# A change to a kernel

A Trainium2 kernel in raw Bass. Each change is traced through the code before it is run; then its result is given, and at the end why.

## The inputs

From the reference program:

~~~python
kernel_name = 'mk_gnn_ffn_d2_gnn_r16_1f936d'
~~~

The reference program's inputs, by name, type and shape:

~~~text
x: float32 [625, 512]
src: int32 [20000]
dst: int32 [20000]
L0_gnn_W_conv: float32 [512, 128]
L0_gnn_b_conv: float32 [128]
L0_gnn_W_lin: float32 [128, 512]
L0_gnn_b_lin: float32 [512]
L0_ffn_Wa: float32 [3, 160, 160]
L0_ffn_ba: float32 [3, 160]
L0_ffn_Ws: float32 [3, 160, 160]
L0_ffn_bs: float32 [3, 160]
L1_gnn_W: float32 [3, 512, 512]
L1_gnn_b: float32 [3, 512]
L1_ffn_Wr: float32 [15, 512]
L1_ffn_br: float32 [15]
L1_ffn_W1: float32 [16, 512, 2048]
L1_ffn_b1: float32 [16, 2048]
L1_ffn_W2: float32 [16, 2048, 512]
L1_ffn_b2: float32 [16, 512]
~~~

## The kernel

This version passes the check below. Parts that the changes do not touch are left out, as marked.

~~~python
from contextlib import ExitStack
import numpy as np
import concourse.bass as bass
from concourse import mybir
F32 = mybir.dt.float32
BF16 = mybir.dt.bfloat16
F16 = mybir.dt.float16
I32 = mybir.dt.int32
U32 = mybir.dt.uint32
ALU = mybir.AluOpType
ACT = mybir.ActivationFunctionType
AX = mybir.AxisListType
N_NODES, DIM, N_EDGES = 625, 512, 20000
NCH = 5
NC = N_NODES // NCH
KD = DIM // 128
HALF = (N_NODES + 1) // 2
NPAD = 2 * HALF
HALVES = ((0, HALF), (HALF, N_NODES))
EPS = 1e-5
RING = 4
GROUP = RING * NC
EG = N_EDGES // GROUP
# ... lines 24 to 28 left out
GM, GT = 128, GE - 128
CASES = 4
# ... lines 31 to 33 left out
NE, HID = 16, 2048
MH = HID // 128
SA, SB_ = 64, 32
ROWS = SA + SB_
FIXED = 2
MORE = (N_NODES - 1) // SA
# ... lines 40 to 46 stand in the diff
        ctx.enter_context(nc.allow_non_contiguous_dma(reason="small bias columns"))
        def sb(name, shape, dt=F32):
            return ctx.enter_context(nc.sbuf_tensor(name, shape, dt))
        def sem(name):
            return ctx.enter_context(nc.semaphore(name))
        w1_sb = [sb(f"w1_{b}", [128, KD, HID]) for b in range(2)]
        w2_sb = [sb(f"w2_{b}", [128, MH, DIM]) for b in range(2)]
        xs = sb("xs", [128, NCH, DIM])
        xn = sb("xn", [128, NCH, DIM])
        XT = sb("XT", [128, 4 * NPAD])
        H = sb("H", [128, NCH * DIM])
        FB = sb("FB", [128, 4 * NPAD])
        C = sb("C", [128, NCH, NPAD])
        G = sb("G", [128, KD * DIM])
        ident = sb("ident", [128, 128])
# ... lines 62 to 67 left out
        iota = sb("iota", [128, NPAD], F16)
# ... lines 69 to 81 left out
        small = sb("small", [128, 760])
        ranges = sb("ranges", [1, 3, NCH], I32)
        npairs_t = sb("npairs_t", [1, 1], I32)
        home = small[:, 728:744]
        thr = small[:, 640:656]
# ... lines 87 to 92 stand in the diff
        assert RING * (SW + DW) // 2 <= 1512
        loops = G[:, 0:NCH * NC].bitcast(BF16)
        ident16 = loops[0:NC, GROUP:GROUP + NC]
        wconv = H[:, 1880:1880 + DIM].rearrange("p (k n) -> p k n", k=KD)
# ... lines 97 to 122 left out
        fold = FB[:, DIM:DIM + 16]
        lgT = FB[:, 640:640 + N_NODES]
        wr_nat = XT[0:15, 1280:1280 + DIM]
        h_sb = H[:, 0:3 * DIM].rearrange("p (t n) -> p t n", t=3)
        xT = [H[:, 1536 + b * KD * SA:1536 + (b + 1) * KD * SA].rearrange("p (k s) -> p k s", k=KD) for b in range(2)]
# ... lines 128 to 145 stand in the diff
            names = " ".join(f"d{i}" for i in range(len(dims)))
            if len(dims) > 1:
                v = v.rearrange(f"p ({names}) -> p {names}", **{f"d{i}": d for i, d in enumerate(dims)})
            return v
        leaf = sv(150, NCH, NE)
        keys = sv(716, NCH)
        oh16 = small[:, 230:230 + NCH * NE // 2].bitcast(BF16).rearrange("p (c e) -> p c e", e=NE)
        s_edges, s_x, s_wconv, s_blin, s_cols = (sem(n) for n in ("edges_in", "x_in", "wconv_in", "blin_in", "cols_in"))
        s_wlin, s_ffnw, s_win, s_gw, s_bg2 = (sem(n) for n in ("wlin_in", "ffnw_in", "win_in", "gnnw_in", "bg2_in"))
        s_w1 = [sem(f"w1_in{b}") for b in range(2)]
        s_w2 = [[sem(f"w2_in{b}_{q}") for q in range(4)] for b in range(2)]
        s_iota, s_ident, s_rev, s_ones, s_loops, s_winz = (sem(n) for n in
            ("iota_ready", "ident_ready", "rev_ready", "ones_ready", "loops_ready", "win_cleared"))
        s_pool = sem("pool_chain")
        s_wz = sem("ffn_weights_cleared")
        s_dve = sem("dve_chain")
        s_var, s_std, s_ln = sem("var_ready"), sem("std_ready"), sem("layernorm_ready")
        s_tp, s_tpc = sem("transposed"), sem("transposed_copied")
        s_h0, s_h0c = sem("h0_ready"), sem("h0_copied")
        s_onehot, s_used = sem("onehot_ready"), sem("onehot_used")
        s_er, s_mm, s_ecol, s_mmrow, s_range = (sem(n) for n in ("edge_floats", "group_min_max", "edge_columns", "min_max_rows", "ranges_ready"))
        s_near, s_dhot, s_go = sem("square_distances"), sem("target_onehot_ready"), sem("group_start")
        s_blk, s_h0s = sem("block_counted"), sem("h0_scaled")
        s_sq, s_disc, s_ct, s_turned, s_A = (sem(n) for n in
            ("sqrt_degree_ready", "inverse_ready", "block_scaled", "block_turned", "adjacency_ready"))
        s_agg0, s_agg0c, s_lin, s_x1 = sem("agg0_ready"), sem("agg0_copied"), sem("lin_ready"), sem("x1_ready")
# ... lines 172 to 178 stand in the diff
        s_lg, s_oh, s_rank, s_table = (sem(n) for n in ("logits", "onehot16", "ranks", "table_ready"))
# ... lines 180 to 193 stand in the diff
        def rows16(n):
            return ((0, n // 16 * 16), (n // 16 * 16, n))
        n_ffnw = [0]
        @block.sync
        def _(sp):
            for i, e in enumerate((src, dst)):
                sp.dma_start(ei[:, i, :], e.rearrange("(g e) -> g e", e=GROUP)).then_inc(s_edges, 16)
            xv = x.rearrange("(c p) d -> p c d", p=NC)
            for a, b in rows16(NC):
                sp.dma_start(xs[a:b, :, :], xv[a:b]).then_inc(s_x, 16)
            sp.dma_start(wconv, Wconv.rearrange("(k p) n -> p k n", p=128)).then_inc(s_wconv, 16)
            sp.wait_ge(s_wz, 1)
            sp.dma_start(bconv_c[:, :], bconv.rearrange("(p a) -> p a", a=1)).then_inc(s_cols, 16)
            for l in range(2):
                sp.dma_start(bg_c[:, l, :], bg[l, :].rearrange("(k p) -> p k", p=128)).then_inc(s_cols, 16)
            sp.dma_start(br_b[0:NC, :], br.rearrange("(a n) -> a n", a=1).to_broadcast([NC, 15])).then_inc(s_cols, 16)
# ... lines 210 to 228 left out
            sp.wait_ge(s_winz, 1)
            for q, (w, b) in enumerate(((Wa, ba), (Ws, bs))):
                for s in range(2):
                    for f0, i0 in ((0, 0), (2, 35)):
                        for f in range(2):
                            r = 2 * (f0 + f) + s
                            sp.dma_start(win[r:r + 1, 2 * q + s, :], w[0, :, i0 + f:i0 + f + 1].rearrange("o a -> a o")).then_inc(s_win, 16)
                    sp.dma_start(win[8 + s:9 + s, 2 * q + s, :], b[0:1, :]).then_inc(s_win, 16)
            for b in range(2):
                for k in range(KD):
                    sp.dma_start(w1_sb[b][:, k, :], W1[b, k * 128:(k + 1) * 128, :]).then_inc(s_w1[b], 16)
                for q in range(4):
                    sp.dma_start(w2_sb[b][:, 4 * q:4 * q + 4, :],
                                 W2[b, q * DIM:(q + 1) * DIM, :].rearrange("(p m) n -> p m n", p=128)).then_inc(s_w2[b][q], 16)
            sp.wait_ge(s_blk, NCH)
            sp.dma_start(blin_b[0:NC, :], blin.rearrange("(a n) -> a n", a=1).to_broadcast([NC, DIM])).then_inc(s_blin, 16)
            sp.wait_ge(s_h0, 2)
            sp.dma_start(wlin, Wlin).then_inc(s_wlin, 16)
            sp.wait_ge(s_y3, 3)
            for l in range(3):
                if l:
                    sp.wait_ge(s_gh, NCH * l)
                sp.dma_start(Gw, Wg[l].rearrange("(k p) n -> p k n", p=128)).then_inc(s_gw, 16)
                if l == 0:
# ... lines 253 to 259 stand in the diff
                for b in range(2):
                    done = 2 * p + b + 1
                    e = sp.value_load(tab[0:1, bass.ds(done + 1, 1)], min_val=0, max_val=NE - 1)
                    for k in range(KD):
                        if k < KD - 1:
                            sp.wait_ge(s_w1u, (done - 1) * (KD - 1) + k + 1)
                        else:
                            sp.wait_ge(s_h, done * 2)
                        sp.dma_start(w1_sb[b][:, k, :], W1[bass.ds(e, 1), k * 128:(k + 1) * 128, :].rearrange("a p n -> (a p) n")).then_inc(s_w1[b], 16)
                    for q in range(4):
# ... lines 270 to 280 stand in the diff
            def link(ins):
                n[0] += 1
                ins.then_inc(s_pool, 1)
                pool.wait_ge(s_pool, n[0])
            nc.gpsimd.iota(iota_i[:, :], pattern=[[1, NPAD]], base=0, channel_multiplier=0).then_inc(s_iota, 1)
            nc.gpsimd.iota(part_i, pattern=[[0, 1]], base=0, channel_multiplier=1)
            nc.gpsimd.iota(rev_i, pattern=[[0, NCH * 4], [-1, 16]], base=16, channel_multiplier=0).then_inc(s_rev, 1)
# ... lines 288 to 297 left out
            nc.gpsimd.memset(S[:, :, NPAD:SW], 1.0).then_inc(s_ones, 1)
            link(nc.gpsimd.memset(loops[:, :], 0.0))
            nc.gpsimd.affine_select(out=ident16, in_=ident16, compare_op=ALU.not_equal, fill=1.0, base=0,
                                    pattern=[[-1, NC]], channel_multiplier=1).then_inc(s_loops, 1)
            nc.gpsimd.memset(G[:, 1024:1024 + 4 * GE], 0.0).then_inc(s_winz, 1)
            pool.wait_ge(s_blk, NCH)
# ... lines 304 to 309 stand in the diff
            def sqrt_var(batches=ALL_CHUNKS):
                for first, end in batches:
                    batch_no[0] += 1
                    act.wait_ge(s_var, batch_no[0])
                    nc.scalar.activation(rstd[0:NC, first:end], rstd[0:NC, first:end], ACT.Sqrt).then_inc(s_std, 1)
            tp_no = [0]
            def copy_chunk(c, bank):
                tp_no[0] += 1
                act.wait_ge(s_tp, tp_no[0])
                nc.scalar.activation(XTn[:, :, c * NC:(c + 1) * NC], P[:, bank, 0:KD * NC].rearrange("p (k n) -> p k n", k=KD),
                                     ACT.Copy).then_inc(s_tpc, 1)
# ... lines 321 to 326 left out
            def target_onehots(t):
# ... lines 328 to 331 left out
                with act.Fori(0, length) as u:
                    act.wait_ge(s_dhot, (base + u) * ACT_D + ACT_D)
                    act.sem_inc(s_go, 1)
# ... lines 335 to 402 left out
            nc.scalar.activation(lgT[:, 0:4 * NC], P[:, 7, 0:4 * NC], ACT.Copy).then_inc(s_lgc, 1)
            copy_chunk(4, 6)
            nc.scalar.activation(rstd[0:1, 0:1], ones[0:1, 0:1], ACT.Gelu)
            act.sem_inc(s_ycp, 1)
            act.wait_ge(s_table, 1)
            last = act.value_load(npairs_t[0:1, 0:1], min_val=NE // 2 - 1, max_val=MAX_PAIRS - 1)
            def tile_out(p, b, end=False):
                i = 2 * p + b
                more = end and b == 0
                act.wait_ge(s_bTc, i + 1)
# ... lines 413 to 419 left out
                if more:
                    act.wait_ge(s_hTB, 1)
                    for m in range(MH):
                        c = 4 * (m % 4) + m // 4
# ... lines 424 to 435 stand in the diff
            for b in range(2):
                tile_out(last, b, end=True)
        @block.tensor
        def _(pe):
# ... lines 440 to 444 left out
            for i in range(2):
                for j in range(RING):
                    at = (i * RING + j) * EG
# ... lines 448 to 450 left out
            for i in range(2):
                mm = nc.tensor.matmul(P[0:1, 7, i * EG:(i + 1) * EG], stats[0:EG, 0, i:i + 1], ident[0:EG, 0:EG], start=True, stop=True)
            mm.then_inc(s_mmrow, 1)
# ... lines 454 to 488 left out
            def conv_chunk(c, bank, at):
                pe.wait_ge(s_tpc, c + 1)
                for k in range(KD):
                    mm = nc.tensor.matmul(P[0:NC, bank, at:at + 128], XTn[:, k, c * NC:(c + 1) * NC],
# ... lines 493 to 498 left out
            for k in range(5):
                bank, at = (6, k * 128) if k < 4 else (7, 128)
# ... lines 501 to 529 left out
            for c in range(NCH):
                for i, (a, b) in enumerate(HALVES):
                    mm = nc.tensor.matmul(P[:, 2 + i, 0:b - a], h0[0:NC, c, :], C[0:NC, c, a:b], start=(c == 0), stop=(c == NCH - 1))
# ... lines 533 to 548 left out
            for g in range(4 * NT):
# ... lines 550 to 557 left out
                if layer == 0:
                    w = win[:, t, 0:GM] if t < CASES else win_tail.rearrange("p c n -> p (c n)")
                    mm = nc.tensor.matmul(bank, w, fT[:, a:b], start=True, stop=True)
                elif t < CASES:
                    tail = slice(t * GT, (t + 1) * GT)
                    nc.tensor.matmul(bank, wmid[:, t // 2, :], ffn_features(0, t)[:, a:b], start=True, stop=False)
                    mm = nc.tensor.matmul(bank, wmid[tail, 2, :], ffn_features(0, CASES)[tail, a:b], start=False, stop=True)
                else:
                    nc.tensor.matmul(bank, wmid[:, 4, :], ffn_features(0, CASES)[:, a:b], start=True, stop=False, skip_group_check=True)
                    for c in range(CASES):
                        mm = nc.tensor.matmul(P[c * GT:(c + 1) * GT, g % 8, 0:b - a], wmid[:, 3, c * GT:(c + 1) * GT],
                                              ffn_features(0, c)[:, a:b], start=False, stop=True, skip_group_check=True)
                mm.then_inc(s_fm, 1)
            for h, (a, b) in enumerate(HALVES):
# ... lines 572 to 574 left out
                for t in range(NT):
                    mm = nc.tensor.matmul(P[0:2 * CASES, 4 + h, 0:b - a], w3_T[:, t, :], ffn_features(1, t)[:, a:b],
# ... lines 577 to 586 left out
            def gnn_h(l, first=False):
                pe.wait_ge(s_gw, 16 * (l + 1))
                for c in range(NCH):
                    if first:
                        pe.wait_ge(s_tpc, NCH + c + 1)
                    for k in range(KD):
                        if not first and c == 0 and k in (0, KD - 1):
                            pe.wait_ge(s_gac, l * (2 * KD) - (2 if k == 0 else 0))
                        mm = nc.tensor.matmul(P[0:NC, c, :], XTn[:, k, c * NC:(c + 1) * NC], Gw[:, k, :], start=(k == 0), stop=(k == KD - 1))
                    mm.then_inc(s_gh, 1)
            gnn_h(0, first=True)
            with pe.Fori(0, 2) as l:
                for g in range(2 * KD):
                    m, (a, b) = g // 2, HALVES[g % 2]
                    for c in range(NCH):
                        if g == 0:
                            pe.wait_ge(s_ghc, l * NCH + c + 1)
                        mm = nc.tensor.matmul(P[:, (5 + g) % 8, 0:b - a], Hn[0:NC, c, m * 128:(m + 1) * 128], C[0:NC, c, a:b],
# ... lines 605 to 607 left out
            for t in range(NCH):
                for c in range(NCH):
                    if t == 0:
                        pe.wait_ge(s_ghc, 2 * NCH + c + 1)
                    mm = nc.tensor.matmul(P[0:NC, (5 + t) % 8, :], C[0:NC, c, t * NC:(t + 1) * NC], Hn[0:NC, c, :],
                                          start=(c == 0), stop=(c == NCH - 1))
                mm.then_inc(s_ga, 1)
            def logits(bank, a, b):
                for k in range(KD):
                    mm = nc.tensor.matmul(P[32 * k:32 * (k + 1), bank, 0:b - a], wr_T[:, k, :], XTn[:, k, a:b], start=True, stop=True)
# ... lines 618 to 620 left out
            for c in range(4):
                pe.wait_ge(s_ln, 3 * NCH + c + 1)
# ... lines 623 to 625 left out
            pe.wait_ge(s_ln, 4 * NCH)
# ... lines 627 to 639 left out
            for j in range(NCH):
                mm = nc.tensor.matmul(P[:, 6, (j + 1) * NE:(NCH + 1) * NE], ones16[0:NC, :],
                                      oh16[0:NC, j:j + 1, :].to_broadcast([NC, NCH - j, NE]), start=False, stop=(j == NCH - 1), skip_group_check=True)
            mm.then_inc(s_rank, 1)
            pe.wait_ge(s_b1, 16)
# ... lines 645 to 684 stand in the diff
                w1b = w1_sb[b][:, :, :].rearrange("p k (q n) -> p k q n", q=4)
                def first_a(h, k):
                    for g in range(2):
                        mm = nc.tensor.matmul(P[g * SA:(g + 1) * SA, h, :], xT[b][:, k, :], w1a[:, k, h, g],
                                              start=(k == 0), stop=(k == KD - 1))
                    if k == KD - 1:
                        mm.then_inc(s_h, 1)
                    elif h == 1:
                        mm.then_inc(s_w1u, 1)
                def first_b(k):
                    for g in range(4):
                        mm = nc.tensor.matmul(P[g * SB_:(g + 1) * SB_, 2, :], xTB[:, k, :], w1b[:, k, g],
                                              start=(k == 0), stop=(k == KD - 1))
                    if k == KD - 1:
                        mm.then_inc(s_hB, 1)
                def turn(to, h):
                    for j in range(4):
                        t = nc.tensor.transpose(P[:, to, j * 128:(j + 1) * 128], h_sb[:, h, j * 128:(j + 1) * 128], ident[:, :])
                    return t
                for k in range(KD):
# ... lines 705 to 711 stand in the diff
                        first_b(k)
# ... lines 713 to 732 stand in the diff
                            mm = nc.tensor.matmul(P[g * SA:(g + 1) * SA, 7, 0:256], hT[:, m, :], w2_sb[b][:, m, g * 256:(g + 1) * 256],
# ... lines 734 to 763 stand in the diff
                    mm.then_inc(s_l2B, 1)
# ... lines 765 to 785 stand in the diff
            def link(ins):
                n[0] += 1
                ins.then_inc(s_dve, 1)
                dve.wait_ge(s_dve, n[0])
            tt, ts, stt = nc.vector.tensor_tensor, nc.vector.tensor_scalar, nc.vector.scalar_tensor_tensor
            dve.wait_ge(s_edges, 32)
            link(nc.vector.tensor_copy(er, ei))
            dve.sem_inc(s_er, 1)
            nc.vector.tensor_reduce(stats[0:EG, 0, 0:1], er[:, 1, :], AX.X, ALU.min)
            nc.vector.tensor_reduce(stats[0:EG, 0, 1:2], er[:, 1, :], AX.X, ALU.max).then_inc(s_mm, 1)
# ... lines 796 to 804 left out
            first = iota[0:1, 0:NCH * NC].rearrange("p (t n) -> p t n", n=NC)[:, :, 0:1].to_broadcast([1, NCH, EG])
# ... lines 806 to 821 left out
            link(ts(cnt, cnt, 1.0, None, ALU.max))
            dve.wait_ge(s_ones, 3)
            link(nc.vector.tensor_tensor_scan(cum5, ones[0:1, 0:NCH], cnt, 0.0, ALU.mult, ALU.add))
            nc.vector.tensor_copy(ranges[0:1, 0, :], lo)
# ... lines 826 to 835 stand in the diff
                lo_g = dve.value_load(ranges[0:1, 0, t:t + 1], min_val=0, max_val=EG - 1)
                length = dve.value_load(ranges[0:1, 1, t:t + 1], min_val=1, max_val=EG)
                base = dve.value_load(ranges[0:1, 2, t:t + 1], min_val=0, max_val=NCH * EG)
                even = t * NC - t % 2
                with dve.Fori(0, length) as u:
# ... lines 841 to 850 left out
            def norm(chunk_ready=None, batches=ALL_CHUNKS):
                for first, end in batches:
                    for c in range(first, end):
                        if chunk_ready:
                            chunk_ready(c)
                        last = nc.vector.bn_stats(stats[0:NC, c, :], xs[0:NC, c, :])
                    link(last)
                    for c in range(first, end):
                        last = nc.vector.bn_aggr(mv[0:NC, c, :], stats[0:NC, c, :])
# ... lines 860 to 881 left out
            for c in range(NCH):
                last = tt(xs[0:NC, c, :], xs[0:NC, c, :], blin_b[0:NC, :], ALU.add)
# ... lines 884 to 919 left out
            ts(y3T[:, 0:HALF], P[0:2 * CASES, 4, 0:HALF], b3_c[:, 0:1], None, ALU.add).then_inc(s_y3c, 1)
# ... lines 921 to 935 left out
            tt(xs[0:NC, :, 128:160], xs[0:NC, :, 128:160], oh[0:NC].rearrange("p (c s) n -> p c (s n)", s=2), ALU.add)
            link(tt(xs[0:NC, :, 160:161], xs[0:NC, :, 160:161], car[0:NC, :].unsqueeze(2), ALU.add))
            norm()
            with dve.Fori(0, 3) as l:
                for c in range(NCH):
# ... lines 941 to 946 stand in the diff
                link(tt(xn[0:NC, c, :], P[0:NC, (5 + c) % 8, :], bg2_b[0:NC, :], ALU.add))
                stt(xs[0:NC, c, :], xn[0:NC, c, :], 0.0, xs[0:NC, c, :], ALU.max, ALU.add).then_inc(s_x3, 1)
                dve.wait_ge(s_x3, c + 1)
            norm(x3_chunk, LAST_CHUNKS)
            dve.wait_ge(s_lgT, 2)
            nc.vector.tensor_copy(lgT[:, 4 * NC:N_NODES], P[:, 0, 0:NC]).then_inc(s_lgc, 1)
# ... lines 953 to 959 left out
            for d in range(4):
# ... lines 961 to 963 left out
                if d == 0:
                    nc.vector.tensor_copy(right[:, :, :, 1], here)
                    link(ts(right[:, :, :, 0], here, -1.0, 1.0, ALU.mult, ALU.add))
                else:
# ... lines 968 to 973 stand in the diff
            cmpo = sv(518, TAB + 2 - NE, NE)
            more, last2, tmp = small[:, 744:750], small[:, 750:751], small[:, 752:756]
            ts(thr[:, :], iota[:, 0:16], float(SA), None, ALU.mult)
            dve.wait_ge(s_rank, 1)
# ... lines 978 to 998 left out
            tt(sel[0:NC], iota[0:NC, 0:SA].unsqueeze(1).to_broadcast([NC, NCH, SA]),
               le[0:NC, :].unsqueeze(2).to_broadcast([NC, NCH, SA]), ALU.is_equal).then_inc(s_sel, 1)
# ... lines 1001 to 1005 left out
            nc.vector.tensor_copy(eid[:, 0:NE], iota[:, 0:NE])
            link(nc.vector.tensor_reduce(tmp[:, 0:1], top[:, :], AX.X, ALU.add))
            link(tt(cmpo[:], cnt16[:, :].unsqueeze(1).to_broadcast([128, TAB + 2 - NE, NE]),
                    iota[:, 0:TAB + 2 - NE].unsqueeze(2).to_broadcast([128, TAB + 2 - NE, NE]), ALU.is_le))
# ... lines 1010 to 1016 stand in the diff
            link(nc.vector.tensor_reduce(tmp[:, 1:2], row, AX.X, ALU.add))
            link(tt(one, one, at2, ALU.subtract))
            tt(tmp[:, 2:3], tmp[:, 1:2], tmp[:, 0:1], ALU.subtract)
            link(tt(tmp[:, 3:4], last2, tmp[:, 0:1], ALU.subtract))
            link(stt(pos, one, tmp[:, 3:4], iota[:, 0:TAB + 2], ALU.mult, ALU.add))
            link(stt(eidf, one, tmp[:, 2:3], eid, ALU.mult, ALU.add))
            nc.vector.tensor_copy(tab[0:1, :], eidf[0:1, :]).then_inc(s_table, 1)
            link(ts(row, pos, float(NE), float(SB_), ALU.min, ALU.mult))
# ... lines 1025 to 1053 stand in the diff
                for t in range(2):
# ... lines 1055 to 1092 stand in the diff
def kernel(**inputs):
    import numpy as _np
    import concourse.bacc as _bacc
    from concourse import mybir as _mybir
# ... lines 1097 to 1107 left out
~~~

## The check

Each version is built for the chip and then run in the instruction-level simulator with its race detector on. The run must end, and the outputs must be finite and agree with the reference within bounds. A version can fail by a data race, a semaphore race, a deadlock, NaN or inf, wrong values, a read of memory that it has not written, or a refusal by the build. The simulator fills memory that was never written with NaN and refuses most reads of bytes that still belong to an earlier tile. The race detector takes semaphore waits and drains, with what follows from them, as order. Queue order serves between TensorE's matmuls and transposes, except in the row-tile case below; on another engine it does not order a compute instruction's write after an earlier compute instruction's read, whatever the distance. It also counts as data races, when nothing orders them, two engines on one PSUM bank and 32-partition quadrant, reads included; two matmuls from different row tiles of one tiling mode into one bank and quadrant; and two Pool instructions in which different Q7 cores both read or both write the same 16 partitions, the cores being counted from each operand's start partition. A wait on an engine's compute instruction covers its earlier compute instructions. Most reads of SBUF or PSUM bytes last written under another tensor's name are refused, padding included.

## Change 1, to the kernel above

~~~diff
--- before.py
+++ after.py
@@ -40,7 +40,7 @@
 MAX_PAIRS = NE // 2 + -(-MORE // 2)
 TAB = 2 * MAX_PAIRS
 ROUND = 12582912.0
-FREE_BANKS = ((0, 1), (2, 5), (3, 4), (6, 7))
+EMPTY = 8192.0
 def build(nc, x, src, dst, Wconv, bconv, Wlin, blin, Wa, ba, Ws, bs, Wg, bg, Wr, br, W1, b1, W2, b2, out):
     ctx = ExitStack()
     with ctx:
@@ -87,6 +87,7 @@
         tab = small[0:1, 684:684 + TAB + 2].bitcast(I32)
         offs = small[:, 518:518 + (TAB + 2) * NCH].rearrange("p (t c) -> p t c", c=NCH)
         P = ctx.enter_context(nc.psum_tensor("P", [128, 8, 512], F32))
+        x_dram = nc.dram_tensor("normed_rows", [N_NODES, DIM], F32, kind="Internal").ap()
         sqd = H[:, 1512:1512 + ACT_D * DW // 2].bitcast(BF16).rearrange("p (r n) -> p r n", r=ACT_D)
         S = H[:, 0:RING * SW // 2].bitcast(BF16).rearrange("p (r n) -> p r n", r=RING)
         D = H[:, RING * SW // 2:RING * (SW + DW) // 2].bitcast(BF16).rearrange("p (r n) -> p r n", r=RING)
@@ -128,18 +129,27 @@
         xTB = H[:, 2048:2048 + KD * SB_].rearrange("p (k s) -> p k s", k=KD)
         hT = FB[:, 0:MH * SA].rearrange("p (m s) -> p m s", m=MH)
         hTB = FB[:, MH * SA:MH * ROWS].rearrange("p (m s) -> p m s", m=MH)
-        y_sb = XT[:, 1024:1280]
-        y_sbB = XT[:, 1280:1280 + DIM]
+        y_sb = [XT[:, 1024 + b * 256:1280 + b * 256] for b in range(2)]
+        y_sbB = XT[:, 384:512]
         sel = XT[:, 1792:1792 + NCH * SA].rearrange("p (c s) -> p c s", c=NCH)
-        selB = XT[:, 0:NCH * SB_].rearrange("p (c s) -> p c s", c=NCH)
+        x_row = XT[:, 0:256]
+        x_rowB = XT[:, 256:384]
+        in_tile = C[:, :, :].rearrange("p c n -> p (c n)")[:, 0:(TAB + 2) * NCH].rearrange("p (t c) -> p t c", c=NCH)
+        tok_tile = C[:, :, :].rearrange("p c n -> p (c n)")[:, 160:160 + (TAB + 2) * NCH].rearrange("p (t c) -> p t c", c=NCH)
+        slots = C[:, :, :].rearrange("p c n -> p (c n)")[:, 320:320 + NCH * SA].rearrange("p (c s) -> p c s", c=NCH)
+        slotsB = C[:, :, :].rearrange("p c n -> p (c n)")[:, 640:640 + NCH * SB_].rearrange("p (c s) -> p c s", c=NCH)
+        rows_f = C[:, :, :].rearrange("p c n -> p (c n)")[:, 800:800 + 2 * (TAB + 2)].rearrange("p (a t) -> p a t", a=2)
+        rows_i = C[:, :, :].rearrange("p c n -> p (c n)")[:, 860:860 + 2 * (TAB + 2)].bitcast(I32).rearrange("p (a t) -> p a t", a=2)
+        row_in, row_out = (C[:, :, :].rearrange("p c n -> p (c n)")[:, 920 + i:921 + i].bitcast(I32) for i in range(2))
+        row_inB, row_outB = (C[:, :, :].rearrange("p c n -> p (c n)")[:, 922 + i:923 + i].bitcast(I32) for i in range(2))
+        spos = C[:, :, :].rearrange("p c n -> p (c n)")[:, 930:930 + NCH]
         b1_nat = G[0:4 * NE, 0:DIM]
-        b1T = G[:, 512:768]
-        bT = [G[:, 768 + b * MH:768 + (b + 1) * MH] for b in range(2)]
-        b2_sb = G[0:NE, 1024:1024 + DIM]
-        bsel = G[0:NE, 1536:1536 + SA]
-        maps = C[:, :, :].rearrange("p c n -> p (c n)")
-        key_row, slot_of, slot_ofB = (maps[:, i * NPAD:i * NPAD + N_NODES] for i in range(3))
-        part, part64, part32, part_t = (small[:, 756 + i:757 + i] for i in range(4))
+        b1T = G[:, 512:512 + NE * (MH + 1)].rearrange("p (e m) -> p e m", e=NE)
+        b1T_flat = G[:, 512:512 + NE * (MH + 1)]
+        bT = [G[:, 800 + b * (MH + 1):800 + (b + 1) * (MH + 1)] for b in range(2)]
+        b2_rows = G[:, 1024:1024 + DIM]
+        part, half_of, quarter_of, part_t = (small[:, 756 + i:757 + i] for i in range(4))
+        token = small[:, 721:721 + NCH]
         def sv(at, *dims):
             n = int(np.prod(dims))
             v = small[:, at:at + n]
@@ -172,7 +182,7 @@
         s_feat, s_fT, s_fTc, s_wmid, s_wmidc = (sem(n) for n in ("feat_ready", "featT", "featT_copied", "wmid_T", "wmid_copied"))
         s_fm, s_fd, s_fa, s_y3 = sem("ffn_mm"), sem("ffn_dve_copied"), sem("ffn_act_copied"), sem("ffn_out_ready")
         s_fTz = sem("inputs_cleared")
-        s_sel, s_selB = sem("tile_selector_ready"), sem("more_selector_ready")
+        s_sel = sem("tile0_selector_ready")
         s_y3c, s_wint = sem("ffn_out_copied"), sem("win_tail_copied")
         s_xsum = sem("x1_plus_norm")
         s_gh, s_ghc, s_ga, s_gac, s_x3 = (sem(n) for n in ("gnn_h", "gnn_h_copied", "gnn_agg", "gnn_agg_copied", "x3_ready"))
@@ -180,14 +190,17 @@
         s_wrz, s_fold, s_lgT, s_lgc = (sem(n) for n in ("router_cleared", "fold_ready", "logits_by_feature", "logits_copied"))
         s_b2, s_b1, s_b1T, s_b1Tc = (sem(n) for n in
             ("b2_in", "b1_in", "b1_transposed", "b1_copied"))
-        s_krow, s_slot, s_bsel, s_comb, s_add = (sem(n) for n in
-            ("key_rows", "slot_map_ready", "bias_selector_ready", "rows_combined", "rows_added"))
+        s_b2z, s_xst, s_ost, s_slots, s_rows, s_idx = (sem(n) for n in
+            ("b2_cleared", "normed_stored", "x3_stored", "slots_ready", "slot_rows", "row_numbers"))
+        s_xr, s_xrB, s_rowB = sem("tile_rows_in"), sem("more_rows_in"), sem("more_cleared")
+        s_yst, s_ystB = [sem(f"tile_out_stored{b}") for b in range(2)], sem("more_out_stored")
+        s_ycpB, s_rin, s_held, s_yfree = sem("more_out_copied"), sem("row_numbers_picked"), sem("gpsimd_held"), sem("tile_out_free")
+        s_xrow, s_xrowc = sem("tile0_rows"), sem("tile0_rows_copied")
         s_xT, s_xTc = sem("tile_transposed"), sem("tile_copied")
         s_h, s_hc, s_hT, s_gelu, s_l2 = (sem(n) for n in ("hidden_bank", "hidden_copied", "hidden_transposed", "gelu_done", "expert_out"))
         s_bTc, s_ycp, s_w1u = sem("tile_bias_copied"), sem("y_copied"), sem("w1_rows_used")
         s_xTB, s_xTBc, s_hB, s_hBc, s_hTB, s_geluB, s_l2B = (sem(n) for n in ("more_transposed",
             "more_copied", "more_hidden", "more_hidden_copied", "more_hidden_transposed", "more_gelu", "more_out"))
-        s_fin, s_out = sem("final_ready"), sem("out_stored")
         block = ctx.enter_context(nc.Block())
         ALL_CHUNKS = ((0, NCH),)
         LAST_CHUNKS = ((0, 3), (3, 4), (4, 5))
@@ -253,7 +266,15 @@
                     sp.dma_start(bg2_b[0:NC, :], bg[2:3, :].to_broadcast([NC, DIM])).then_inc(s_bg2, 16)
             sp.wait_ge(s_gh, NCH * 3)
             sp.dma_start(b1_nat, b1.rearrange("e (q n) -> (e q) n", q=4)).then_inc(s_b1, 16)
-            sp.dma_start(b2_sb, b2).then_inc(s_b2, 16)
+            sp.wait_ge(s_b2z, 1)
+            sp.dma_start(b2_rows[0:NE, :], b2).then_inc(s_b2, 16)
+            for c in range(NCH):
+                sp.wait_ge(s_x3, c + 1)
+                for a, b in rows16(NC):
+                    sp.dma_start(out[c * NC + a:c * NC + b, :], xs[a:b, c, :]).then_inc(s_ost, 16)
+                sp.wait_ge(s_ln, 3 * NCH + c + 1)
+                for a, b in rows16(NC):
+                    sp.dma_start(x_dram[c * NC + a:c * NC + b, :], xn[a:b, c, :]).then_inc(s_xst, 16)
             sp.wait_ge(s_table, 1)
             last = sp.value_load(npairs_t[0:1, 0:1], min_val=NE // 2 - 1, max_val=MAX_PAIRS - 1)
             with sp.Fori(0, last) as p:
@@ -270,11 +291,6 @@
                         sp.wait_ge(s_l2, 4 * (done - 1) + q + 1)
                         sp.dma_start(w2_sb[b][:, 4 * q:4 * q + 4, :],
                                      W2[bass.ds(e, 1), q * DIM:(q + 1) * DIM, :].rearrange("a (p m) n -> p (a m) n", p=128)).then_inc(s_w2[b][q], 16)
-            for c in range(NCH):
-                sp.wait_ge(s_fin, c + 1)
-                for i, (a, b) in enumerate(rows16(NC)):
-                    sp.dma_start(out[c * NC + a:c * NC + b, :], xs[a:b, c, :]).then_inc(s_out, 16)
-            sp.wait_ge(s_out, 16 * 2 * NCH)
         @block.gpsimd
         def _(pool):
             n = [0]
@@ -304,6 +320,58 @@
             nc.gpsimd.memset(fT, 0.0).then_inc(s_fTz, 1)
             pool.wait_ge(s_fTc, 1)
             nc.gpsimd.tensor_tensor(xs[0:NC, :, :], xs[0:NC, :, :], xn[0:NC, :, :], ALU.add).then_inc(s_xsum, 1)
+            pool.wait_ge(s_gh, NCH * 3)
+            nc.gpsimd.memset(b2_rows, 0.0).then_inc(s_b2z, 1)
+            pool.sem_inc(s_yfree, 2)
+            pool.wait_ge(s_xst, 16 * 2 * NCH)
+            pool.wait_ge(s_table, 1)
+            last = pool.value_load(npairs_t[0:1, 0:1], min_val=NE // 2 - 1, max_val=MAX_PAIRS - 1)
+            pool.wait_ge(s_idx, 2)
+            def hold(sem, value):
+                pool.wait_ge(sem, value)
+                pool.sem_inc(s_held, 1)
+            def pick(to, which, i, count):
+                nc.gpsimd.tensor_copy(to, rows_i[:, which, bass.ds(i, 1)]).then_inc(s_rin, 1)
+                hold(s_rin, count)
+            def gather(i, count):
+                pick(row_in, 0, i, count)
+                nc.gpsimd.indirect_dma_start(out=x_row, out_offset=None, in_=x_dram.rearrange("t (g n) -> (t g) n", g=2),
+                                             in_offset=bass.IndirectOffsetOnAxis(ap=row_in, axis=0),
+                                             bounds_check=2 * N_NODES - 1, oob_is_err=False).then_inc(s_xr, 16)
+            def scatter(i, b, count):
+                pick(row_out, 0, i, count)
+                nc.gpsimd.indirect_dma_start(out=out.rearrange("t (g n) -> (t g) n", g=2),
+                                             out_offset=bass.IndirectOffsetOnAxis(ap=row_out, axis=0), in_=y_sb[b], in_offset=None,
+                                             bounds_check=2 * N_NODES - 1, oob_is_err=False, compute_op=ALU.add).then_inc(s_yst[b], 16)
+            pool.wait_ge(s_xT, 1)
+            gather(1, 1)
+            pick(row_inB, 1, 2 * last, 2)
+            pool.wait_ge(s_rowB, 1)
+            nc.gpsimd.indirect_dma_start(out=x_rowB, out_offset=None, in_=x_dram.rearrange("t (g n) -> (t g) n", g=4),
+                                         in_offset=bass.IndirectOffsetOnAxis(ap=row_inB, axis=0),
+                                         bounds_check=4 * N_NODES - 1, oob_is_err=False).then_inc(s_xrB, 16)
+            pool.wait_ge(s_ost, 16 * 2 * NCH)
+            with pool.Fori(0, last) as p:
+                for b in range(2):
+                    i = 2 * p + b
+                    hold(s_xT, i + 2)
+                    gather(i + 2, 2 * i + 3)
+                    hold(s_ycp, i + 2)
+                    scatter(i, b, 2 * i + 4)
+                    hold(s_yst[b], 16 * p + 16)
+                    pool.sem_inc(s_yfree, 1)
+            hold(s_ycp, 2 * last + 2)
+            scatter(2 * last, 0, 4 * last + 3)
+            pick(row_outB, 1, 2 * last, 4 * last + 4)
+            pool.wait_ge(s_ycpB, 1)
+            nc.gpsimd.indirect_dma_start(out=out.rearrange("t (g n) -> (t g) n", g=4),
+                                         out_offset=bass.IndirectOffsetOnAxis(ap=row_outB, axis=0), in_=y_sbB, in_offset=None,
+                                         bounds_check=4 * N_NODES - 1, oob_is_err=False, compute_op=ALU.add).then_inc(s_ystB, 16)
+            hold(s_ycp, 2 * last + 3)
+            scatter(2 * last + 1, 1, 4 * last + 5)
+            for b in range(2):
+                hold(s_yst[b], 16 * last + 32)
+            pool.wait_ge(s_ystB, 16)
         @block.scalar
         def _(act):
             batch_no = [0]
@@ -424,12 +492,12 @@
                         g = nc.scalar.activation(hTB[:, m, :], P[:, 0, c * SB_:(c + 1) * SB_], ACT.Gelu, bias=bT[b][:, m:m + 1])
                         if m % 4 == 3:
                             g.then_inc(s_geluB, 1)
+                act.wait_ge(s_yfree, i + 1)
                 act.wait_ge(s_l2, 4 * i + 4)
+                nc.scalar.activation(y_sb[b], P[:, 7, 0:256], ACT.Copy).then_inc(s_ycp, 1)
                 if more:
                     act.wait_ge(s_l2B, 1)
-                    for g in range(4):
-                        nc.scalar.activation(y_sbB[g * SB_:(g + 1) * SB_, g * 128:(g + 1) * 128], P[g * SB_:(g + 1) * SB_, 5, 0:128], ACT.Copy)
-                nc.scalar.activation(y_sb, P[:, 7, 0:256], ACT.Copy).then_inc(s_ycp, 1)
+                    nc.scalar.activation(y_sbB, P[:, 5, 0:128], ACT.Copy).then_inc(s_ycpB, 1)
             with act.Fori(0, last) as p:
                 for b in range(2):
                     tile_out(p, b)
@@ -645,40 +713,33 @@
             for r in range(4):
                 t = nc.tensor.transpose(P[:, 5, r * 4 * NE:(r + 1) * 4 * NE], b1_nat.rearrange("p (n r) -> p r n", r=4)[:, r, :], ident[0:4 * NE, 0:4 * NE])
             t.then_inc(s_b1T, 1)
-            def select(i):
-                pe.wait_ge(s_sel, i + 1)
-                for k in range(KD):
-                    for c in range(NCH):
-                        mm = nc.tensor.matmul(P[:, 6, k * SA:(k + 1) * SA], xn[0:NC, c, k * 128:(k + 1) * 128], sel[0:NC, c, :],
-                                              start=(c == 0), stop=(c == NCH - 1))
-                mm.then_inc(s_xT, 1)
+            def turn_rows(i):
+                for j in range(2):
+                    t = nc.tensor.transpose(P[:, 6, 256 + j * 128:256 + (j + 1) * 128], x_row[:, j * 128:(j + 1) * 128], ident[:, :])
+                t.then_inc(s_xT, 1)
             keep_warm(4, xn[0:NC, 0, :], bank=4)
-            select(0)
+            pe.wait_ge(s_sel, 1)
             for c in range(NCH):
-                mm = nc.tensor.matmul(P[:, 2 + 2 * (c // 4), (c % 4) * NC:(c % 4 + 1) * NC], keys[0:NC, c:c + 1].to_broadcast([NC, 128]),
-                                      ident[0:NC, 0:NC], start=True, stop=True)
-            mm.then_inc(s_krow, 1)
-            pe.wait_ge(s_b2, 16)
+                for g in range(2):
+                    mm = nc.tensor.matmul(P[g * SA:(g + 1) * SA, 6, 0:256], sel[0:NC, c, :], xn[0:NC, c, g * 256:(g + 1) * 256],
+                                          start=(c == 0), stop=(c == NCH - 1))
+            mm.then_inc(s_xrow, 1)
+            pe.wait_ge(s_xrowc, 1)
+            turn_rows(0)
+            pe.wait_ge(s_slots, 1)
+            for which, n, at in ((0, SA, slots), (1, SB_, slotsB)):
+                for c in range(NCH):
+                    for g in range(128 // n):
+                        mm = nc.tensor.matmul(P[g * n:(g + 1) * n, 7, which * 32:which * 32 + TAB + 2], at[0:NC, c, :],
+                                              tok_tile[0:NC, :, c], start=(c == 0), stop=(c == NCH - 1), skip_group_check=True)
+            mm.then_inc(s_rows, 1)
             pe.wait_ge(s_table, 1)
             last = pe.value_load(npairs_t[0:1, 0:1], min_val=NE // 2 - 1, max_val=MAX_PAIRS - 1)
-            def combine(c, banks, more=False):
-                for g in range(2):
-                    mm = nc.tensor.matmul(P[0:NC, banks[g], 0:256], slot_of[g * SA:(g + 1) * SA, c * NC:(c + 1) * NC],
-                                          y_sb[g * SA:(g + 1) * SA, :], start=True, stop=not more, skip_group_check=more)
-                if more:
-                    for g in range(2):
-                        mm = nc.tensor.matmul(P[0:NC, banks[g], 0:256], slot_ofB[:, c * NC:(c + 1) * NC],
-                                              y_sbB[:, g * 256:(g + 1) * 256], start=False, stop=True, skip_group_check=True)
-                mm.then_inc(s_comb, 1)
+            pe.wait_ge(s_b2z, 1)
+            pe.wait_ge(s_b2, 16)
             def tile(p, b, end=False):
                 i = 2 * p + b
                 more = end and b == 0
-                def combine_last(c):
-                    if c == 0:
-                        pe.wait_ge(s_slot, i + 1)
-                        pe.wait_ge(s_ycp, i + 1)
-                    pe.wait_ge(s_add, 5 * i + c + 1)
-                    combine(c, (2, 5), more=end and b == 1)
                 pe.wait_ge(s_xTc, i + 1)
                 pe.wait_ge(s_w1[b], 16 * KD * (p + 1))
                 w1a = w1_sb[b][:, :, :].rearrange("p k (h g n) -> p k h g n", h=2, g=2)
@@ -705,7 +766,6 @@
                     first_a(0, k)
                 if more:
                     pe.wait_ge(s_xTBc, 1)
-                    pe.wait_ge(s_add, 5 * i + 1)
                 for k in range(KD):
                     first_a(1, k)
                     if more:
@@ -713,20 +773,18 @@
                     if k == 0:
                         pe.wait_ge(s_hc, 2 * i + 1)
                         turn(3, 0).then_inc(s_hT, 1)
-                if not more:
-                    combine_last(0)
+                pe.wait_ge(s_bTc, i + 1)
+                pe.wait_ge(s_ycp, i + 1)
+                for g in range(2):
+                    nc.tensor.matmul(P[g * SA:(g + 1) * SA, 7, 0:256], bT[b][:, MH:MH + 1].to_broadcast([128, SA]),
+                                     b2_rows[:, g * 256:(g + 1) * 256], start=True, stop=False)
+                if not (end and b):
+                    pe.wait_ge(s_xr, 16 * i + 16)
+                    turn_rows(i + 1)
                 pe.wait_ge(s_hc, 2 * i + 2)
                 turn(4, 1).then_inc(s_hT, 1)
-                if not (end and b):
-                    select(i + 1)
-                if not more:
-                    combine_last(1)
                 def second_a(q):
                     pe.wait_ge(s_w2[b][q], 16 * (p + 1))
-                    if q == 0:
-                        pe.wait_ge(s_bsel, i + 1)
-                        for g in range(2):
-                            nc.tensor.matmul(P[g * SA:(g + 1) * SA, 7, 0:256], bsel, b2_sb[:, g * 256:(g + 1) * 256], start=True, stop=False)
                     pe.wait_ge(s_gelu, 4 * i + q + 1)
                     for m in range(4 * q, 4 * q + 4):
                         for g in range(2):
@@ -734,30 +792,22 @@
                                                   start=False, stop=(m == MH - 1))
                     mm.then_inc(s_l2, 1)
                 def second_b(q):
+                    pe.wait_ge(s_geluB, q + 1)
                     if q == 0:
                         for g in range(4):
-                            nc.tensor.matmul(P[g * SB_:(g + 1) * SB_, 5, 0:128], bsel[:, 0:SB_], b2_sb[:, g * 128:(g + 1) * 128], start=True, stop=False)
-                    pe.wait_ge(s_geluB, q + 1)
+                            nc.tensor.matmul(P[g * SB_:(g + 1) * SB_, 5, 0:128], bT[b][:, MH:MH + 1].to_broadcast([128, SB_]),
+                                             b2_rows[:, g * 128:(g + 1) * 128], start=True, stop=False)
                     for m in range(4 * q, 4 * q + 4):
                         for g in range(4):
                             mm = nc.tensor.matmul(P[g * SB_:(g + 1) * SB_, 5, 0:128], hTB[:, m, :], w2_sb[b][:, m, g * 128:(g + 1) * 128],
                                                   start=False, stop=(m == MH - 1))
                     return mm
-                pe.wait_ge(s_ycp, i + 1)
                 second_a(0)
                 if more:
                     pe.wait_ge(s_hBc, 1)
                     turn(0, 2).then_inc(s_hTB, 1)
-                    combine_last(0)
                 for q in range(1, 4):
-                    if not more:
-                        combine_last(q + 1)
-                    elif q == 3:
-                        pe.wait_ge(s_add, 5 * i + 6)
                     second_a(q)
-                    if more and q < 3:
-                        combine_last(2 * q - 1)
-                        combine_last(2 * q)
                 if more:
                     for q in range(4):
                         mm = second_b(q)
@@ -765,21 +815,12 @@
             with pe.Fori(0, last) as p:
                 for b in range(2):
                     tile(p, b)
-            pe.wait_ge(s_selB, 1)
-            for k in range(KD):
-                for c in range(NCH):
-                    t = nc.tensor.matmul(P[:, 1, k * SB_:(k + 1) * SB_], xn[0:NC, c, k * 128:(k + 1) * 128], selB[0:NC, c, :],
-                                         start=(c == 0), stop=(c == NCH - 1))
+            pe.wait_ge(s_xrB, 16)
+            pe.wait_ge(s_hc, 4 * last)
+            t = nc.tensor.transpose(P[:, 1, 0:128], x_rowB, ident[:, :])
             t.then_inc(s_xTB, 1)
             for b in range(2):
                 tile(last, b, end=True)
-            pe.wait_ge(s_slot, 2 * last + 3)
-            pe.wait_ge(s_ycp, 2 * last + 3)
-            pe.wait_ge(s_add, 10 * last + 11)
-            for c in range(NCH):
-                if c == 4:
-                    pe.wait_ge(s_fin, 1)
-                combine(c, FREE_BANKS[c % 4])
         @block.vector
         def _(dve):
             n = [0]
@@ -826,10 +867,6 @@
             nc.vector.tensor_copy(ranges[0:1, 1, :], cnt)
             tt(ranges[0:1, 2, :], cum5, cnt, ALU.subtract).then_inc(s_range, 1)
             dve.wait_ge(s_range, 1)
-            link(ts(part_t, part, float(SA), None, ALU.is_ge))
-            link(stt(part64, part_t, -float(SA), part, ALU.mult, ALU.add))
-            link(ts(part_t, part64, float(SB_), None, ALU.is_ge))
-            link(stt(part32, part_t, -float(SB_), part64, ALU.mult, ALU.add))
             dve.sem_inc(s_used, RING)
             dve.sem_inc(s_dhot, ACT_D)
             def onehots(t):
@@ -941,6 +978,13 @@
                     dve.wait_ge(s_gh, l * NCH + c + 1)
                     ts(Hn[0:NC, c, :], P[0:NC, c, :], dis_c[0:NC, c:c + 1], None, ALU.mult).then_inc(s_ghc, 1)
             nc.vector.tensor_reduce(fold, ident[:, :].rearrange("p (k o) -> p o k", k=4)[:, 0:16, :], AX.X, ALU.add).then_inc(s_fold, 1)
+            link(ts(part_t, part, 32.0, None, ALU.is_ge))
+            ts(half_of, part, 64.0, -2.0, ALU.is_ge, ALU.add)
+            link(stt(quarter_of, part, 64.0, part_t, ALU.is_ge, ALU.add))
+            link(stt(quarter_of, part, 96.0, quarter_of, ALU.is_ge, ALU.add))
+            link(ts(quarter_of, quarter_of, -4.0, None, ALU.add))
+            link(ts(token, iota[:, 0:NCH], float(NC), part, ALU.mult, ALU.add))
+            ts(token, token, 1.0, None, ALU.add)
             dve.wait_ge(s_bg2, 16)
             def x3_chunk(c):
                 dve.wait_ge(s_ga, 4 * KD + c + 1)
@@ -968,6 +1012,7 @@
                     link(tt(right[:, :, :, 1], level[d][0:NC], here, ALU.mult))
                     link(tt(right[:, :, :, 0], level[d][0:NC], right[:, :, :, 1], ALU.subtract))
             nc.vector.tensor_copy(oh16[0:NC], leaf[0:NC]).then_inc(s_oh, 1)
+            nc.vector.memset(x_rowB, 0.0).then_inc(s_rowB, 1)
             cnt16, top, big, cap, jump, extra = (sv(230 + 16 * i, NE) for i in (3, 4, 5, 6, 7, 8))
             cmp, val, le = sv(374, NE, MORE), sv(518, NCH, NE), keys
             eid, pos, row, one, cmpq = (small[:, 374 + 28 * i:374 + 28 * (i + 1)] for i in range(5))
@@ -1010,7 +1055,7 @@
             link(nc.vector.tensor_reduce(eid[:, NE:TAB + 2], cmpo[:], AX.X, ALU.add))
             link(ts(eid, eid, float(NE - 1), None, ALU.min))
             at2 = cmpq
-            eidf, slotA, slotB = eid, pos, row
+            eidf = eid
             link(ts(at2, iota[:, 0:TAB + 2], last2, None, ALU.is_equal))
             ts(one, iota[:, 0:TAB + 2], tmp[:, 0:1], None, ALU.is_equal)
             link(tt(row, eid, at2, ALU.mult))
@@ -1025,29 +1070,35 @@
             link(stt(one, pos, float(SA), row, ALU.mult, ALU.add))
             link(tt(offs[0:NC], keys[0:NC, :].unsqueeze(1).to_broadcast([NC, TAB + 2, NCH]),
                     one[0:NC, :].unsqueeze(2).to_broadcast([NC, TAB + 2, NCH]), ALU.subtract))
-            def selector(to, n, i, first):
-                off = small[0:NC, bass.ds(518 + i * NCH, NCH)]
-                return tt(to[0:NC], iota[0:NC, first:first + n].unsqueeze(1).to_broadcast([NC, NCH, n]),
-                          off.unsqueeze(2).to_broadcast([NC, NCH, n]), ALU.is_equal)
             dve.wait_ge(s_b1T, 1)
-            nc.vector.tensor_copy(b1T.rearrange("p (e r) -> p r e", r=4), P[:, 5, 0:256].rearrange("p (r e) -> p r e", r=4)).then_inc(s_b1Tc, 1)
+            nc.vector.tensor_copy(b1T[:, :, 0:MH].rearrange("p e (q r) -> p e q r", r=4),
+                                  P[:, 5, 0:256].rearrange("p (r e q) -> p e q r", r=4, q=4))
+            nc.vector.tensor_copy(b1T[:, :, MH], ident[:, 0:NE]).then_inc(s_b1Tc, 1)
             def copy_inputs(i, b):
                 dve.wait_ge(s_xT, i + 1)
-                nc.vector.tensor_copy(xT[b], P[:, 6, 0:KD * SA].rearrange("p (k s) -> p k s", k=KD)).then_inc(s_xTc, 1)
+                nc.vector.tensor_copy(xT[b].rearrange("p (g j) s -> p j g s", g=2),
+                                      P[:, 6, 256:512].rearrange("p (j g s) -> p j g s", j=2, g=2)).then_inc(s_xTc, 1)
             dve.wait_ge(s_table, 1)
+            dve.wait_ge(s_xrow, 1)
+            nc.vector.tensor_copy(x_row, P[:, 6, 0:256]).then_inc(s_xrowc, 1)
             copy_inputs(0, 0)
-            selector(sel, SA, 1, 0).then_inc(s_sel, 1)
+            link(ts(in_tile[0:NC], offs[0:NC], 0.0, None, ALU.is_ge))
+            link(stt(in_tile[0:NC], offs[0:NC], float(ROWS), in_tile[0:NC], ALU.is_lt, ALU.mult))
+            link(tt(offs[0:NC], offs[0:NC], in_tile[0:NC], ALU.mult))
+            link(nc.vector.tensor_reduce(spos[0:NC, :], offs[0:NC].rearrange("p t c -> p c t"), AX.X, ALU.add))
+            tt(tok_tile[0:NC], in_tile[0:NC], token[0:NC, :].unsqueeze(1).to_broadcast([NC, TAB + 2, NCH]), ALU.mult)
+            tt(slots[0:NC], iota[0:NC, 0:SA].unsqueeze(1).to_broadcast([NC, NCH, SA]),
+               spos[0:NC, :].unsqueeze(2).to_broadcast([NC, NCH, SA]), ALU.is_equal)
+            tt(slotsB[0:NC], iota[0:NC, SA:ROWS].unsqueeze(1).to_broadcast([NC, NCH, SB_]),
+               spos[0:NC, :].unsqueeze(2).to_broadcast([NC, NCH, SB_]), ALU.is_equal).then_inc(s_slots, 1)
+            dve.wait_ge(s_rows, 1)
+            for which, per, of in ((0, 2.0, half_of), (1, 4.0, quarter_of)):
+                v = P[:, 7, which * 32:which * 32 + TAB + 2]
+                link(ts(rows_f[:, which, :], v, 0.5, EMPTY, ALU.is_lt, ALU.mult))
+                link(stt(rows_f[:, which, :], v, per, rows_f[:, which, :], ALU.mult, ALU.add))
+                ts(rows_i[:, which, :], rows_f[:, which, :], of, None, ALU.add).then_inc(s_idx, 1)
             dve.wait_ge(s_b1Tc, 1)
             last = dve.value_load(npairs_t[0:1, 0:1], min_val=NE // 2 - 1, max_val=MAX_PAIRS - 1)
-            dve.wait_ge(s_krow, 1)
-            nc.vector.tensor_copy(key_row[:, 0:4 * NC], P[:, 2, 0:4 * NC])
-            link(nc.vector.tensor_copy(key_row[:, 4 * NC:N_NODES], P[:, 4, 0:NC]))
-            ts(slotA, one, part64, None, ALU.add)
-            ts(slotB, one, part32, float(SA), ALU.add, ALU.add)
-            nc.vector.memset(XT[:, 1024:1280 + DIM], 0.0)
-            link(nc.vector.memset(slot_of, 0.0))
-            dve.sem_inc(s_slot, 1)
-            dve.sem_inc(s_add, 1)
             def tile_copies(p, b, end=False):
                 i = 2 * p + b
                 e = dve.value_load(tab[0:1, bass.ds(i, 1)], min_val=0, max_val=NE - 1)
@@ -1055,38 +1106,19 @@
                     dve.wait_ge(s_h, 2 * i + t + 1)
                     nc.vector.tensor_copy(h_sb[:, t, :].rearrange("p (r n) -> p r n", r=4), P[:, t, :].rearrange("p (n r) -> p r n", r=4)).then_inc(s_hc, 1)
                     if t == 0:
-                        nc.vector.tensor_copy(bT[b], b1T[:, bass.ds(e * MH, MH)]).then_inc(s_bTc, 1)
-                        ts(bsel, part[0:NE, :].to_broadcast([NE, SA]), eidf[0:NE, bass.ds(i, 1)], None, ALU.is_equal).then_inc(s_bsel, 1)
+                        nc.vector.tensor_copy(bT[b], b1T_flat[:, bass.ds(e * (MH + 1), MH + 1)]).then_inc(s_bTc, 1)
                 if end and b == 0:
                     dve.wait_ge(s_hB, 1)
                     nc.vector.tensor_copy(h_sb[:, 2, :].rearrange("p (r n) -> p r n", r=4), P[:, 2, :].rearrange("p (n r) -> p r n", r=4)).then_inc(s_hBc, 1)
                 if not (end and b):
                     copy_inputs(i + 1, 1 - b)
-                    if not (end and b == 0):
-                        selector(sel, SA, i + 2, 0).then_inc(s_sel, 1)
-                for c in range(NCH):
-                    dve.wait_ge(s_comb, 5 * i + c + 1)
-                    for g in range(2):
-                        half = xs[0:NC, c, g * 256:(g + 1) * 256]
-                        add = tt(half, half, P[0:NC, (2, 5)[g], 0:256], ALU.add)
-                    add.then_inc(s_add, 1)
-                if end and b == 0:
-                    ts(slot_ofB, key_row, slotB[:, bass.ds(i, 1)], None, ALU.is_equal)
-                ts(slot_of, key_row, slotA[:, bass.ds(i, 1)], None, ALU.is_equal).then_inc(s_slot, 1)
             with dve.Fori(0, last) as p:
                 for b in range(2):
                     tile_copies(p, b)
-            selector(selB, SB_, 2 * last, SA).then_inc(s_selB, 1)
             dve.wait_ge(s_xTB, 1)
             nc.vector.tensor_copy(xTB, P[:, 1, 0:KD * SB_].rearrange("p (k s) -> p k s", k=KD)).then_inc(s_xTBc, 1)
             for b in range(2):
                 tile_copies(last, b, end=True)
-            for c in range(NCH):
-                dve.wait_ge(s_comb, 10 * last + 11 + c)
-                for g in range(2):
-                    half = xs[0:NC, c, g * 256:(g + 1) * 256]
-                    add = tt(half, half, P[0:NC, FREE_BANKS[c % 4][g], 0:256], ALU.add)
-                add.then_inc(s_fin, 1)
 _INS = ["x", "src", "dst", "L0_gnn_W_conv", "L0_gnn_b_conv", "L0_gnn_W_lin", "L0_gnn_b_lin", "L0_ffn_Wa", "L0_ffn_ba",
         "L0_ffn_Ws", "L0_ffn_bs", "L1_gnn_W", "L1_gnn_b", "L1_ffn_Wr", "L1_ffn_br", "L1_ffn_W1", "L1_ffn_b1",
         "L1_ffn_W2", "L1_ffn_b2"]
~~~

### Trace

1. Hunks in order.
   - Constants: `FREE_BANKS` goes, `EMPTY = 8192.0` comes.
   - Names: `x_dram` is new. `y_sb` becomes two buffers at XT 1024:1536, with `x_row` 0:256, `x_rowB` 256:384 and `y_sbB` 384:512. C gets `in_tile`, `tok_tile`, `slots`, `slotsB`, `rows_f`, `rows_i`, four row columns and `spos`. G gets `b1T` 17 wide, `bT` and `b2_rows`.
   - Semaphores: `s_selB`, `s_krow`, `s_slot`, `s_bsel`, `s_comb`, `s_add`, `s_fin`, `s_out` go. `s_b2z`, `s_xst`, `s_ost`, `s_slots`, `s_rows`, `s_idx`, `s_xr`, `s_xrB`, `s_rowB`, `s_yst`, `s_ystB`, `s_ycpB`, `s_rin`, `s_held`, `s_yfree`, `s_xrow`, `s_xrowc` come.
   - Sync: stores xs to `out` and xn to `x_dram`; the final stores go.
   - GpSimd: memset of `b2_rows`, gathers, accumulating scatters.
   - Scalar: waits `s_yfree`, writes `y_sb[b]`, then `y_sbB`.
   - Tensor: first tile into bank 6, transposes into 6, row numbers into 7, bias through `bT[:, MH]`; combines go.
   - Vector: index arithmetic, copies; additions go.

2. Sizes. MORE = 624 // 64 = 9, MAX_PAIRS = 8 + 5 = 13, TAB + 2 = 28. In C: `in_tile` 0:140, `tok_tile` 160:300, `slots` 320:640, `slotsB` 640:800, `rows_f` 800:856, `rows_i` 860:916, columns 920 to 923, `spos` 930:935. C has 3130 columns, so none overlap. In G: `b1T` 512:784, `bT` 800:834, `b2_rows` 1024:1536. Disjoint.

3. Is the row number right? For token t, `tok_tile` carries t+1; `half_of` is -2 or -1, so 2(t+1)-2+g = 2t+g. An empty slot gives 8192-2 = 8190, above 1249. Quarters: 4(t+1)-4+g, and 8188 is above 2499. Empty slots are skipped. Correct.

4. Is the gathered layout right? Partition g*64+s holds half g. Transpose j puts x[s, g*256+j*128+p] at 256+j*128+g*64+s, and the copy `"p (g j) s -> p j g s"` gives k = 2g+j. Correct. For B, k = g from 32-row groups, also correct.

5. Do bias and row-number matmuls collide in bank 7? The row numbers are read by Vector before `s_idx`. Tile 0's bias waits `pe.wait_ge(s_bTc, i + 1)`, which a later Vector instruction raises, and that covers the earlier reads. Later tiles wait `s_ycp` i+1, the copy of tile i-1. Each g starts its group on its own two quadrants, which the Trainium skill's PSUM page gives as the cleared zone. Closed.

6. Does a removed `s_add` wait leave a bank open? Banks 2 and 5 now serve only B in the loop's tail; bank 5's bias table was read before `s_b1Tc`. The B transpose in bank 1 waits `s_hc` 4*last, and `first_a(1, k)` waits `s_xTBc`. Closed.

7. `b2_rows`: the memset waits `s_gh` 15, the load waits `s_b2z`, the tensor engine waits `s_b2` 16. All 128 rows are written. `x_row` is filled completely by the Vector copy before any gather skips rows; `x_rowB` is cleared under `s_rowB`. Closed.

8. Gather counts. `gather(1, 1)` runs before the loop; `hold(s_xT, i + 2)` precedes `gather(i + 2, 2 * i + 3)`. i=0: `s_xr` 16 lets the tensor engine transpose tile 1, `s_xT` becomes 2, and gather 2 goes out. Last trip i = 2*last-1: gather 2*last+1. Tile 2*last waits `s_xr` 16*(2*last+1), which is exactly the number issued. `s_rin`: 1, 2, then 3 and 4 for i=0, up to 4*last+2, then +3, +4, +5. All agree.

9. Output counts. `s_ycp` starts with the explicit 1, so tile i's copy makes it i+2, as `hold(s_ycp, i + 2)` asks. `s_yfree` starts at 2 and ends at 2*last+2, which tile 2*last+1 needs. No cycle there.

10. Scatter completion counts. Does `s_yst[b]` reach every value waited for? In the loop, `scatter(i, b, ...)` adds 16 to `s_yst[b]` once per p, and `hold(s_yst[b], 16 * p + 16)` matches: p=0 gives 16, p=3 gives 64, p=last-1 gives 16*last. After the loop, `scatter(2 * last, 0, ...)` adds 16 to `s_yst[0]` and `scatter(2 * last + 1, 1, ...)` adds 16 to `s_yst[1]`. Both end at 16*last + 16. The B scatter increments `s_ystB`, not these.

11. The closing lines are `for b in range(2): hold(s_yst[b], 16 * last + 32)`. With last = 7 each semaphore ends at 7*16 + 16 = 128, while the wait asks for 144. Could an initial increment fill the gap? The only pre-increment is `pool.sem_inc(s_yfree, 2)`, on another semaphore. Each scatter's completion increment amounts to 16 in all, by its `.then_inc(s_yst[b], 16)`, with nothing beyond it. GpSimd therefore stops for ever at b=0, whatever last is.

12. Remaining place: `pick(row_out, 0, 2*last+1, ...)` rewrites `row_out` with no wait on `s_yst[0]` since the scatter of tile 2*last. The wait on the `row_outB` copy covers earlier GpSimd instructions; whether the offset read belongs to the instruction or to the transfer is not stated. This remains possible only. Likewise `in_tile` accepts offsets up to 95 for every tile; whether adjacent extra tiles can share a token rests on left-out key arithmetic and the data.

13. Weighing: the stuck wait is certain on every schedule and for every value of `last`; the `row_out` reuse and the offset range are only possible. The forecast is a run that does all its transfers and then never ends on GpSimd.

Verdict before the run: it deadlocks (chance of passing: 3 in 100).

### Result

The version failed with a data race.

~~~text
RaceCondition: Single-core race (core 0)
WRITE(C) without proper synchronization with prior op READ(C) that updates tile_out_stored0 to 128, but this WRITE only waited on tile_out_stored0 >= 112.
Prior Instruction I-512 :  PL DMACopy out=[dt.float32@out_0_set:[[256, 1250], [1, 256]]] in=[dt.float32@XT_set+1024:[[2504, 128], [1, 256]], dt.int32@C_set+921:[[3130, 128], [1, 1]], R[Pool_val_1249_510]] queue=qPoolDynamic mode=Copy oob_is_err=False cce_op=AluOpType.add single_packet=False ant_dge_precooked=False  update:S[tile_out_stored0]+=16
Current Instruction I-526 :  PL TensorCopy out=[dt.int32@C_set+921:[[3130, 128], [1, 1]]] in=[dt.int32@C_set:R[Pool_tmp_531][[3130, 128], [1, 1]]]  update:S[row_numbers_picked]++1
~~~

## Trying a fix

Step 12 found `row_out` (C_set+921), which I-526 rewrites while I-512 awaits `tile_out_stored0` 128, only 112 having been waited for. Step 11's impossible 144 still follows. A repair needs the missing wait, a reachable closing count, and the loop's drain of each accumulating scatter.

~~~diff
--- before.py
+++ after.py
@@ -363,4 +363,5 @@
             hold(s_ycp, 2 * last + 2)
             scatter(2 * last, 0, 4 * last + 3)
+            hold(s_yst[0], 16 * last + 16)
             pick(row_outB, 1, 2 * last, 4 * last + 4)
             pool.wait_ge(s_ycpB, 1)
@@ -368,9 +369,8 @@
                                          out_offset=bass.IndirectOffsetOnAxis(ap=row_outB, axis=0), in_=y_sbB, in_offset=None,
                                          bounds_check=4 * N_NODES - 1, oob_is_err=False, compute_op=ALU.add).then_inc(s_ystB, 16)
+            pool.wait_ge(s_ystB, 16)
             hold(s_ycp, 2 * last + 3)
             scatter(2 * last + 1, 1, 4 * last + 5)
-            for b in range(2):
-                hold(s_yst[b], 16 * last + 32)
-            pool.wait_ge(s_ystB, 16)
+            hold(s_yst[1], 16 * last + 16)
         @block.scalar
         def _(act):
~~~

With `last` 7 the new wait asks 128 of `s_yst[0]`, exactly what the scatter supplies, before `row_out` is rewritten. The B scatter is drained at 16 and `s_yst[1]` also closes at 128. No other engine must act on these waits, so no cycle arises. Remaining risk: wrong values, hidden by the race, from the index arithmetic or from extra tiles whose windows overlap; `last` 7 leaves no such tile. Chance of passing: 83 in 100.

The patched version passed the check.

The run confirms that the patched version ends without a reported race; it was not run on a chip. The patch cures the `row_out` reuse but over-orders: for `row_out` the new hold need only stand before the last `pick(row_out, ...)`, not before the `row_outB` copy and its scatter. That "A repair needs" the "drain of each accumulating scatter" is not shown, since the earlier `s_ystB` wait was not tested alone. The tail scatters no longer overlap. "`last` 7 leaves no such tile" guesses at left-out key and table lines.

## Why change 1 failed

The deciding rule is the message's: the offset read of an indirect DMA counts as unfinished until the DMA's own semaphore increment follows from a wait or an explicit drain. Before the change no `row_out` existed: rows were combined by matmuls and stored from `xs`. Whether a chip would be harmed by the race is unclear; the Trainium skill's DMA page makes the completion semaphore the ordering that a kernel author has.

The trace in hindsight. Step 12 found the pair but left it "possible only", resting on "The wait on the `row_outB` copy covers earlier GpSimd instructions". That covering rule does not reach the reads of a DMA, which has a completion semaphore of its own; the step left this open. The code showed the contrast: the loop holds `s_yst[b]` after each scatter, and in the loop `row_in` is rewritten only after `hold(s_xT, i + 2)`, whose transpose waited for `s_xr`. The two post-loop scatters that share `row_out` had no such wait between them.

Step 13 then ranked by certainty of the hang and missed that the rewrite comes before the final holds in program order, with no wait there to order it. The race was as certain as the hang and met first.

Steps 10 and 11 stand on the arithmetic, though step 11's "The only pre-increment" is false: `act.sem_inc(s_ycp, 1)` is another, also on a semaphore that cannot fill the gap. That hang was never run, since the check stopped earlier; the patched version closes at `16 * last + 16` and ends. Step 12's `in_tile` question stays open: the patch does not alter that test.

To carry over. Treat the row numbers that an indirect DMA reads as in use until its full completion count follows from a wait or an explicit GpSimd drain, on the rewriting engine itself or on another whose later signal it waits for, as with `row_in`. Check each rewrite, above all in the code after a loop that holds the wait inside.
